# A change to a kernel

A Trainium2 kernel in raw Bass. Each change is traced through the code before it is run; then its result is given, and at the end why.

## The inputs

The reference program's inputs, by name, type and shape:

~~~text
x: float32 [128, 32, 256]
ctx_1024: float32 [128, 257, 256]
L0_xattn_Wq: float32 [256, 256]
L0_xattn_bq: float32 [256]
L0_xattn_Wk: float32 [256, 256]
L0_xattn_bk: float32 [256]
L0_xattn_Wv: float32 [256, 256]
L0_xattn_bv: float32 [256]
L0_xattn_Wo: float32 [256, 256]
L0_xattn_bo: float32 [256]
L0_attn_q_w: float32 [256, 256]
L0_attn_q_b: float32 [256]
L0_attn_k_w: float32 [256, 256]
L0_attn_k_b: float32 [256]
L0_attn_v_w: float32 [256, 256]
L0_attn_v_b: float32 [256]
L0_attn_o_w: float32 [256, 256]
L0_attn_o_b: float32 [256]
L0_attn_qn_scale: float32 [256]
L0_attn_kn_scale: float32 [256]
L0_ffn_gate_w: float32 [256, 8]
L0_ffn_gate_b: float32 [8]
L0_ffn_w1: float32 [8, 256, 1024]
L0_ffn_b1: float32 [8, 1024]
L0_ffn_w2: float32 [8, 1024, 256]
L0_ffn_b2: float32 [8, 256]
~~~

## The kernel

This version passes the check below. Parts that the changes do not touch are left out, as marked.

~~~python
from contextlib import ExitStack
import numpy as np
import concourse.bass as bass
from concourse import mybir
F32 = mybir.dt.float32
F32R = mybir.dt.float32r
BF16 = mybir.dt.bfloat16
I32 = mybir.dt.int32
ALU = mybir.AluOpType
ACT = mybir.ActivationFunctionType
AX = mybir.AxisListType
P = 128
B, L, D = 128, 32, 256
S = 257
SM = 256
H, HD = 16, 16
C = D // P
TB = P // L
T = B * L // P
HH = H // C
MT = H * L // P
E, CAP, F = 8, 160, 1024
FT = F // P
CR = CAP - P
ROW = 2 * D + 2
SCALE = 1.0 / np.sqrt(HD)
# ... lines 27 to 33 left out
def constants():
# ... lines 35 to 51 left out
    put("token", (E * CAP + p)[:, None])
    put("mhalf", -0.5)
    put("sentinel", 0.0)
# ... lines 55 to 60 stand in the diff
def floor0(count):
    return max(count, 0)
def build(nc, a, out):
    ctx = ExitStack()
    with ctx:
        def sb(name, shape, dt=F32):
            return ctx.enter_context(nc.sbuf_tensor(name, shape, dt))
# ... lines 68 to 72 left out
        wq, wk, wv, wo, av, ao = (sb(n, [P, C, D]) for n in ("wq", "wk", "wv", "wo", "av", "ao"))
        aqk = sb("aqk", [P, C, 2 * D])
        gw = sb("gw", [P, C, E])
        const = sb("const", [P, NCONST])
        wk_p, wv_p, av_p = (sb(n, [P, 2, C, D], F32R) for n in ("wk_p", "wv_p", "av_p"))
        b_qz = sb("b_qz", [P, C, 2])
        aqk_p = sb("aqk_p", [P, 2, C, 2 * D], F32R)
# ... lines 80 to 84 left out
        r_qk = sb("r_qk", [P, 2 * D])
        r_g = sb("r_g", [P, E])
        ctxT = sb("ctxT", [P, 2, C, 2, S])
# ... lines 88 to 97 left out
        att = sb("att", [P, C, P])
        xr, x1, x1b, y1, sq = (sb(n, [P, D]) for n in ("xr", "x1", "x1b", "y1", "sq"))
        y1T_p = sb("y1T_p", [P, 2, C, P], F32R)
        qk, qkc, qks = sb("qk", [P, 2 * D]), sb("qkc", [P, 2 * D]), sb("qks", [P, 2 * D])
        qkT = sb("qkT", [P, 2 * C, P])
        qbd2 = sb("qbd2", [P, C, HH, P])
        v2a = sb("v2a", [P, H, HD + 1])
        th, tabs, sneg = (sb(n, [P, 2 * D]) for n in ("th", "tabs", "sneg"))
        ssum, rsum2 = sb("ssum", [P, H]), sb("rsum2", [P, H])
        att2n, att2 = sb("att2n", [P, D]), sb("att2", [P, C, P])
        row = sb("row", [P, ROW])
        y2T = sb("y2T", [P, C, P])
# ... lines 110 to 113 left out
        msq, mse, rrms = sb("msq", [P, 1]), sb("mse", [P, 1]), sb("rrms", [P, 1])
        logit, lm, nlm, ex, se = (sb(n, [P, w]) for n, w in (("logit", E), ("lm", 1), ("nlm", 1), ("ex", E), ("se", 1)))
        eqr, top, oh = sb("eqr", [P, E]), sb("top", [P, 1]), sb("oh", [P, E], BF16)
# ... lines 117 to 124 stand in the diff
        ffb = sb("ffb", [P, E * (FT + C)])
        b1 = ffb[:, 0:E * FT].rearrange("p (e t) -> p e t", e=E)
        b2 = ffb[:, E * FT:E * (FT + C)].rearrange("p (e c) -> p e c", e=E)
# ... lines 128 to 134 left out
        score = ps("score", [P, MT, 512])
        kps, vps = ps("kps", [P, 2 * SM]), ps("vps", [P, C, D])
        shared = ps("shared", [P, 512])
        gather = ps("gather", [P, C, 2, P])
        sh_c = shared[:, 0:C * P].rearrange("p (c n) -> p c n", c=C)
        spare = score[:, 1, 0:C * P]
# ... lines 141 to 147 stand in the diff
            pt_done pta_evac ptb_evac pv_done ext_step
            xrb_done o1_ps x1_step x1_done x1_pow y1_done sq_done rms_step rrms_done x1b_done y1t_ps
# ... lines 150 to 156 stand in the diff
            settled""".split()
        s = {n: sem(n) for n in names}
        ctx_in = [sem("ctx_in0"), sem("ctx_in1")]
        block = ctx.enter_context(nc.Block())
        def settle(eng):
            eng.sem_inc(s["settled"], 1)
        def load_paired(eng, dst, src, done):
            for n in range(C):
                for e in range(C):
# ... lines 166 to 175 stand in the diff
            return k["sin"].rearrange("p (d o) -> p d o", o=2)[:, :, o].unsqueeze(1).to_broadcast([P, 2 * H, HD // 2])
        def once(t, n=0):
            return t == n
        def norms_ahead(i):
            return i <= T - 3
        @block.sync
        def _(sp):
            def load_ctx(t, r):
                sp.wait_ge(s["ctx_parts"], floor0(TB * (t - 1) + 2 * r + 2))
# ... lines 185 to 218 left out
            def body(i, half):
# ... lines 220 to 239 left out
                if s1:
                    if once(i, 1):
                        sp.wait_ge(s["zeroed"], 1)
                    sp.wait_ge(s["qkT_done"], i)
                    send_diag(lambda h: qkT[HD * h:HD * (h + 1), 0:C, :],
                              lambda h: qbd2[HD * h:HD * (h + 1), :, h, :], "qbd2_in")
                if i <= T - 3:
                    load_ctx(i + 2, 1)
# ... lines 248 to 256 stand in the diff
                sp.dma_start(b_[:, r, :], slots[bass.ds(CAP * e + P, CR), columns]).then_inc(s[f"{done}{r}"], 16)
            for r in range(2):
# ... lines 259 to 261 left out
            for i in range(0, E // 2 - 1):
                for r in range(2):
                    e = 2 * i + r
                    sp.wait_ge(s["dt_ps"], e + 1)
# ... lines 266 to 279 left out
        def _(pe):
            mm = nc.tensor.matmul
# ... lines 282 to 291 left out
                    last = nc.tensor.transpose(sh_c[:, c], xn[:, c * P:(c + 1) * P], k["ident"])
# ... lines 293 to 342 left out
            def transpose_probs(t, j, c):
                pe.wait_ge(s["norm_done"], 2 * (TB * t + j) + c + 1)
                for g in range(2):
                    for n in range(2):
                        at = n * HH * L + g * P
# ... lines 348 to 350 left out
            def weighted_values(t, j):
                b = TB * t + j
                pe.wait_ge(s["v_evac"], b + 1)
                if j == 0:
                    pe.wait_ge(s["ext_step"], floor0(2 * t))
                for c in range(C):
                    pe.wait_ge(s["ptb_evac" if c else "pta_evac"], b + 1)
                    for g in range(4):
                        for n in range(2):
                            last = mm(gather[32 * g:32 * g + 32, c, :, j * L:(j + 1) * L],
                                      vv[:, b_slot(j), n, c * P + 32 * g:c * P + 32 * g + 32],
# ... lines 362 to 371 stand in the diff
                for c in range(C):
                    last = nc.tensor.transpose(to[:, c], x[:, c * P:(c + 1) * P], k["ident"])
                last.then_inc(s[done], 1)
            def project_qk(t):
# ... lines 376 to 383 left out
            def project_v2(t, lo, hi):
                pe.wait_ge(s["y1T_parts"], t + 1)
                steps = [(c, x, y) for c in range(C) for x, y in PASSES]
                for c, x, y in steps[lo:hi]:
                    last = mm(spare, y1T_p[:, x, c, :], av_p[:, y, c, :],
                              start=(c, x) == (0, LO), stop=(c, y) == (C - 1, LO))
                if hi == 6:
                    last.then_inc(s["v2_ps"], 1)
            def transpose_qk(t):
                pe.wait_ge(s["rope_done"], t + 1)
# ... lines 394 to 409 stand in the diff
                        pe.wait_ge(s["zeroed"], 2)
# ... lines 411 to 424 stand in the diff
                pe.wait_ge(s["seen_done"], t + 1)
# ... lines 426 to 435 stand in the diff
            turn("xnT_done", 1)
            transpose_queries(0)
# ... lines 438 to 445 left out
            def body(i, half):
                q, xa, s1, s2 = stages(i)
                t1, t2 = i - 1, i - 2
                t3 = (t2 - 1) if i >= 3 else None
                between = {
                    (0, 1): s2 and (lambda: (turn("relu_done", t2 + 1), scores2(t2))),
# ... lines 452 to 458 stand in the diff
                                     s1 and (spare_free(xa, i, 1), transpose_rows(y1, "y1_done", t1, "y1t_ps", spare_c)),
                                     t3 is not None and (spare_free(xa, i, 1, 1), positions(t3))),
                    (1, 4): s2 and (lambda: self_values(t2, range(11, H))),
# ... lines 462 to 468 stand in the diff
                    (3, 3): s1 and (lambda: (spare_free(xa, i, 3), project_v2(t1, 0, 2))),
                    (3, 4): lambda: (s1 and project_v2(t1, 2, 6), s2 and (turn("logit_done", t2 + 1), gate(t2))),
# ... lines 471 to 474 left out
                for j in range(TB):
# ... lines 476 to 491 left out
                    short(j, 4)
                    if xa:
# ... lines 494 to 505 stand in the diff
            turn("dt_evac", 0)
            def transpose_dispatched(i, r):
# ... lines 508 to 511 left out
                    nc.tensor.transpose(dps[:, c, 0:P], y_a[:, r, c * P:(c + 1) * P], k["ident"])
# ... lines 513 to 521 left out
                    nc.tensor.transpose(kps[:, c * P:(c + 1) * P], eo[:, c, 0:P], k["ident"])
                    last = nc.tensor.transpose(vps[0:CR, 0, c * P:(c + 1) * P], eo[:, c, P:CAP], k["ident"])
# ... lines 524 to 559 left out
        def _(act):
# ... lines 561 to 569 left out
            def copy_rows(dst, src, ready, t, done):
                act.wait_ge(s[ready], t + 1)
                af(dst, src, ACT.Copy).then_inc(s[done], 1)
# ... lines 573 to 592 left out
            def keys(t, r, c):
# ... lines 594 to 596 left out
                af(kT[:, r, c, :, 0:SM], kps[:, :].rearrange("p (j s) -> p j s", j=2), ACT.Identity, bias=b_k[:, c:c + 1],
                   scale=1.0).then_inc(s["k_evac"], 1)
# ... lines 599 to 610 left out
            def probsT(t, j):
                b = TB * t + j
                if j == 2:
                    act.wait_ge(s["pt_done"], 2 * b + 1)
                    af(probT[:, 0, :, :].rearrange("p n x -> p (n x)"), score[:, 0, :], ACT.Copy).then_inc(s["pta_evac"], 1)
                act.wait_ge(s["pt_done"], 2 * b + 2)
                af(probT[:, 1, :, :].rearrange("p n x -> p (n x)"), score[:, 2, :], ACT.Copy).then_inc(s["ptb_evac"], 1)
            def rows_hi(t):
                act.wait_ge(s["y1t_ps"], t + 1)
                act.wait_ge(s["v2_ps"], t)
                af(y1T_p[:, HI], spare_c, ACT.Copy).then_inc(s["y1T_hi"], 1)
            def squares(t):
# ... lines 623 to 633 stand in the diff
            def sigmoid_exp(t):
                act.wait_ge(s["relu_done"], t + 1)
                af(sneg[:, :], sneg[:, :], ACT.Exp, scale=float(-SCALE)).then_inc(s["sneg_exp"], 1)
            def gate_exp(t):
                act.wait_ge(s["logit_done"], t + 1)
                act.wait_ge(s["route_step"], floor0(4 * t))
                af(ex[:, :], logit[:, :], ACT.Exp, bias=nlm[:, 0:1], scale=1.0, accum_out=se[:, 0:1]).then_inc(s["ex_done"], 1)
# ... lines 641 to 658 left out
            def body(i, half):
                q, xa, s1, s2 = stages(i)
                t1, t2 = i - 1, i - 2
                for j in range(TB):
# ... lines 663 to 697 left out
                    if j == 0 and s2:
                        sigmoid_abs(t2)
                    if xa:
# ... lines 701 to 712 stand in the diff
                for f in range(FT):
                    if f % 3 == 0:
                        act.wait_ge(s["h_ps"], 3 * e + f // 3 + 1)
                    af(hid[:, f, :], hps[f // 3][:, f % 3, :], ACT.Gelu_apprx_tanh,
                       bias=b1[:, bass.ds(e, 1), f:f + 1].rearrange("p a b -> p (a b)"), scale=1.0).then_inc(s["hid_done"], 1)
# ... lines 718 to 721 left out
        def _(dve):
# ... lines 723 to 739 left out
            def norm_x(t):
                dve.wait_ge(s["xq_in"], 16 * (t + 1))
                norm_stats(xq[:, :], "q", "xn_stat", 3 * t)
                dve.wait_ge(s["xn_pow"], t)
                v.tensor_scalar(ve["q"][:, :], mv["q"][:, 1:2], 1e-5, None, ALU.add).then_inc(s["xn_stat"], 1)
# ... lines 745 to 778 left out
                v.tensor_copy(probT[:, 0, :, :].rearrange("p n x -> p (n x)"), score[:, 0, :]).then_inc(s["pta_evac"], 1)
# ... lines 780 to 789 left out
                v.scalar_tensor_tensor(att[:, :, :], gather[:, :, 1, :], k["odd"], att[:, :, :], ALU.mult, ALU.add
                                       ).then_inc(s["ext_step"], 1)
# ... lines 792 to 796 left out
            def residual1(t):
                dve.wait_ge(s["o1_ps"], t + 1)
                dve.wait_ge(s["xrb_done"], t + 1)
                dve.wait_ge(s["x1b_done"], t)
                v.tensor_tensor(x1[:, :], shared[:, 0:D], xr[:, :], ALU.add).then_inc(s["x1_step"], 1)
            def residual1_stats(t):
                dve.wait_ge(s["x1_step"], 3 * t + 1)
                v.bn_stats(stat["1"][:, :], x1[:, :]).then_inc(s["x1_step"], 1)
            def residual1_mean(t):
                dve.wait_ge(s["x1_step"], 3 * t + 2)
                settle(dve)
                v.bn_aggr(mv["1"][:, :], stat["1"][:, :]).then_inc(s["x1_step"], 1)
                dve.wait_ge(s["x1_step"], 3 * t + 3)
                v.tensor_scalar(ve["1"][:, :], mv["1"][:, 1:2], 1e-5, None, ALU.add).then_inc(s["x1_done"], 1)
            def norm1(t):
                dve.wait_ge(s["x1_pow"], t + 1)
                v.tensor_scalar(y1[:, :], x1[:, :], mv["1"][:, 0:1], rstd["1"][:, 0:1], ALU.subtract, ALU.mult
                                ).then_inc(s["y1_done"], 1)
            def rows_lo(t):
                dve.wait_ge(s["y1T_hi"], t + 1)
                v.tensor_tensor(y1T_p[:, LO], spare_c, y1T_p[:, HI].bitcast(F32), ALU.subtract).then_inc(s["y1T_parts"], 1)
# ... lines 818 to 829 left out
            def rope_add(t):
                dve.wait_ge(s["qkc_done"], t + 1)
                dve.wait_ge(s["qks_done"], t + 1)
                v.tensor_tensor(qk[:, :], qkc[:, :], qks[:, :], ALU.add).then_inc(s["rope_done"], 1)
            def evac_v2(t):
                dve.wait_ge(s["v2_ps"], t + 1)
                v.tensor_tensor(v2a[:, :, 0:HD], spare.rearrange("p (h d) -> p h d", d=HD),
                                r_v2[:, :].rearrange("p (h d) -> p h d", d=HD), ALU.add).then_inc(s["v2_done"], 1)
            def sigmoid_product(t):
# ... lines 839 to 862 stand in the diff
                dve.wait_ge(s["x2_step"], 3 * t + 2)
                settle(dve)
# ... lines 865 to 878 stand in the diff
            def choose(t):
                dve.wait_ge(s["route_step"], 4 * t + 2)
# ... lines 881 to 891 stand in the diff
                dve.wait_ge(s["cum_ps"], t + 1)
                dve.wait_ge(s["oh_done"], t + 1)
                v.tensor_tensor(cumoh[:, :], counts, oh[:, :], ALU.mult).then_inc(s["cum_read"], 1)
                v.tensor_tensor(seen[:, :], seen[:, :], oh[:, :], ALU.add).then_inc(s["seen_done"], 1)
                dve.wait_ge(s["cum_read"], t + 1)
                v.tensor_reduce(pos[:, :], cumoh[:, :], AX.X, ALU.add).then_inc(s["pos_done"], 1)
            v.memset(qbd2[:], 0.0).then_inc(s["zeroed"], 1)
# ... lines 899 to 925 left out
            def body(i, half):
# ... lines 927 to 994 left out
                if s2:
                    norm2(t2)
# ... lines 997 to 1014 stand in the diff
                dve.wait_ge(s["dt_ps"], e + 1)
                dve.wait_ge(s["h_ps"], floor0(3 * e))
# ... lines 1017 to 1045 left out
        def _(pool):
            g = nc.gpsimd
            def power(n, ready, count, t, done):
                pool.wait_ge(s[ready], count)
                g.tensor_tensor(rstd[n][:, :], ve[n][:, :], k["mhalf"], ALU.pow).then_inc(s[done], 1)
            def residual_bias(t):
                pool.wait_ge(s["xr_in"], 16 * (t + 1))
                g.tensor_tensor(xr[:, :], xr[:, :], r_o[:, :], ALU.add).then_inc(s["xrb_done"], 1)
            def rms(t):
                pool.wait_ge(s["sq_done"], t + 1)
                settle(pool)
                g.tensor_scalar(mse[:, :], msq[:, :], 1e-8, None, ALU.add).then_inc(s["rms_step"], 1)
                pool.wait_ge(s["rms_step"], t + 1)
                g.tensor_tensor(rrms[:, :], mse[:, :], k["mhalf"], ALU.pow).then_inc(s["rrms_done"], 1)
            def residual_bias2(t):
                pool.wait_ge(s["y1_done"], t + 1)
                pool.wait_ge(s["x2_step"], floor0(3 * (t - 1) + 1))
                g.tensor_tensor(x1b[:, :], x1[:, :], r_o2[:, :], ALU.add).then_inc(s["x1b_done"], 1)
# ... lines 1064 to 1092 stand in the diff
                pool.wait_ge(s["route_step"], 4 * (t + 1))
                settle(pool)
# ... lines 1095 to 1101 stand in the diff
                t1, t2 = i - 1, i - 2
                if once(i):
                    power("q", "xn_stat", 6, 1, "xn_pow")
# ... lines 1105 to 1111 left out
                if s2:
                    power("2", "x2_done", t2 + 1, t2, "x2_pow")
                if norms_ahead(i):
# ... lines 1115 to 1123 stand in the diff
                    settle(pool)
                    for rows, res in ((x_a, fa), (x_b, fb)):
                        g.indirect_dma_start(out=out, out_offset=bass.IndirectOffsetOnAxis(
# ... lines 1127 to 1129 left out
def kernel(x, ctx_1024, L0_xattn_Wq, L0_xattn_bq, L0_xattn_Wk, L0_xattn_bk, L0_xattn_Wv, L0_xattn_bv, L0_xattn_Wo,
# ... lines 1131 to 1135 left out
    ctxT = np.asarray(ctx_1024).transpose(2, 0, 1)
# ... lines 1137 to 1154 left out
~~~

## The check

Each version is built for the chip and then run in the instruction-level simulator with its race detector on. The run must end, and the outputs must be finite and agree with the reference within bounds. A version can fail by a data race, a semaphore race, a deadlock, NaN or inf, wrong values, a read of memory that it has not written, or a refusal by the build. The simulator fills memory that was never written with NaN and refuses most reads of bytes that still belong to an earlier tile. The race detector takes semaphore waits and drains, with what follows from them, as order. Queue order serves between TensorE's matmuls and transposes, except in the row-tile case below; on another engine it does not order a compute instruction's write after an earlier compute instruction's read, whatever the distance. It also counts as data races, when nothing orders them, two engines on one PSUM bank and 32-partition quadrant, reads included; two matmuls from different row tiles of one tiling mode into one bank and quadrant; and two Pool instructions in which different Q7 cores both read or both write the same 16 partitions, the cores being counted from each operand's start partition. A wait on an engine's compute instruction covers its earlier compute instructions. Most reads of SBUF or PSUM bytes last written under another tensor's name are refused, padding included.

## Change 1, to the kernel above

~~~diff
--- before.py
+++ after.py
@@ -55,6 +55,7 @@
     t[:, CONST["sentinel"][0]] = np.full(P, 1 << 20, np.int32).view(np.float32)
     return t
 PASSES = ((1, 0), (0, 0), (0, 1))
+HOLDS = (8, 3, 0, 5, 2, 4, 2, 3, 24)
 HI, LO = 0, 1
 def paired(x):
     return x.rearrange("p (m e x) -> p e m x", m=4, e=C)
@@ -117,8 +118,7 @@
         seen = sb("seen", [P, E], BF16)
         cumoh, pos = sb("cumoh", [P, E]), sb("pos", [P, 1])
         first, slot, off, kept, slotf = (sb(n, [P, 1]) for n in ("first", "slot", "off", "kept", "slotf"))
-        away, token = sb("away", [P, 1]), sb("token", [P, 1])
-        sloti = sb("sloti", [P, 1], I32)
+        sloti, sloti_a, sloti_z = (sb(n, [P, 1], I32) for n in ("sloti", "sloti_a", "sloti_z"))
         w1 = sb("w1", [P, 2, C, F])
         w2 = sb("w2", [P, 2, FT, D])
         ffb_rows = sb("ffb_rows", [E * (FT + C), P])
@@ -141,7 +141,12 @@
         spare2_c = score[:, 3, 0:C * P].rearrange("p (c n) -> p c n", c=C)
         spare_c = spare.rearrange("p (c n) -> p c n", c=C)
         counts = score[:, 3, C * P:C * P + E]
-        sh_heads = shared[:, 0:H * (HD + 1)].rearrange("p (h d) -> p h d", d=HD + 1)
+        sh_heads, k_heads = (x[:, 0:H * (HD + 1)].rearrange("p (h d) -> p h d", d=HD + 1) for x in (shared, kps))
+        A, Z = T - 2, T - 1
+        half_c = score[:, 2, 0:P]
+        last_c = vps[:, 0, :].rearrange("p (c n) -> p c n", c=C)
+        halves2 = shared[:, 0:D], score[:, 2, 0:D]
+        row_z = ctxT[:, 0, 0].rearrange("p j s -> p (j s)")
         names = """const_in wq_in wkv_in weights_in bf_consts scaled zeroed last_in nlast_done bk_done vlast_done last_ps
             xq_in bq_in xr_in xn_stat xn_pow xn_done qt_ps xnT_done q_ps qT_done bq_done
             k_done k_evac v_done v_evac s_done max_done exp_done rsum_done norm_done
@@ -150,7 +155,7 @@
             qk_ps qk_done qkc_done qks_done rope_done v2_ps v2_done qkt_ps qkT_done qbd2_in s2_ps sig_flat
             pv2_ps ssum_step att2n_done at2_ps att2_done o2_ps x2_step x2_done x2_pow y2_done x2_out
             y2t_ps y2T_done g_ps route_step logit_done ex_done oh_done cum_ps pos_step cum_read seen_done pos_done
-            slot_step slot_done sent slots_init slots_zero away_done top_done
+            slot_step slot_done sent slots_init slots_zero top_done qbd_act qbd_dve sloti_done
             th_done relu_done tabs_done sneg_exp
             y_in0 y_in1 x_in0 x_in1 w1_in0 w1_in1 w2_in0 w2_in1 ffb_in ffb_ps ffb_done wk_in wv_in dt_ps dt_evac h_ps hid_done eo_ps eo_done et_ps fin_done fin_out0 fin_out1
             wparts_hi wparts_done ctx_hi ctx_parts y1T_hi y1T_parts
@@ -166,10 +171,10 @@
                     eng.dma_start(dst[:, n, e * P:(e + 1) * P].rearrange("p (m x) -> p m x", m=4),
                                   paired(src[n * P:(n + 1) * P, :])[:, e]).then_inc(s[done], 16)
         def tiles(body):
-            for i in range(T + 2):
+            for i in range(T):
                 body(i, i % 2)
         def stages(i):
-            return i <= T - 2, i <= T - 1, 1 <= i <= T, 2 <= i
+            return i <= T - 2, i <= T - 1, 1 <= i, 2 <= i
         def pairs(x):
             return x[:, :].rearrange("p (h d o) -> p h d o", d=HD // 2, o=2)
         def sines(o):
@@ -248,9 +253,13 @@
                 if once(i, 2):
                     load_experts()
                 if s2:
-                    sp.wait_ge(s["x2_done"], i - 1)
-                    sp.dma_start(out[bass.ds(P * (i - 2), P), :], row[:, D:2 * D]).then_inc(s["x2_out"], 16)
+                    store_x2(i - 2, row)
+            def store_x2(t, src):
+                sp.wait_ge(s["x2_done"], t + 1)
+                sp.dma_start(out[bass.ds(P * t, P), :], src[:, D:2 * D]).then_inc(s["x2_out"], 16)
             tiles(body)
+            store_x2(A, row)
+            store_x2(Z, row_z)
             sp.wait_ge(s["sent"], 16 * T)
             def load_rows(e, r, a_, b_, columns, done):
                 sp.dma_start(a_[:, r, :], slots[bass.ds(CAP * e, P), columns]).then_inc(s[f"{done}{r}"], 16)
@@ -362,10 +371,10 @@
                                       probT[:, c, n, 2 * L * g:2 * L * (g + 1)].rearrange("p (h q) -> p h q", h=2),
                                       start=n == 0, stop=n == 1)
                 last.then_inc(s["pv_done"], 1)
-            def project_out(x, w, ready, count, t, done):
+            def project_out(x, w, ready, count, done, to=shared):
                 pe.wait_ge(s[ready], count)
                 for c in range(C):
-                    last = mm(shared[:, 0:D], x[:, c, :], w[:, c, :], start=c == 0, stop=c == C - 1)
+                    last = mm(to[:, 0:D], x[:, c, :], w[:, c, :], start=c == 0, stop=c == C - 1)
                 last.then_inc(s[done], 1)
             def transpose_rows(x, ready, t, done, to):
                 pe.wait_ge(s[ready], t + 1)
@@ -394,16 +403,16 @@
                 for c in range(2 * C):
                     last = nc.tensor.transpose(shared[:, c * P:(c + 1) * P], qk[:, c * P:(c + 1) * P], k["ident"])
                 last.then_inc(s["qkt_ps"], 1)
-            def scores2(t):
-                pe.wait_ge(s["qbd2_in"], 16 * HH * (t + 1))
+            def scores2(t, to=shared):
+                pe.wait_ge(s["qbd2_in"], 16 * HH * min(t + 1, Z))
                 for c in range(C):
                     for j in range(TB):
-                        last = mm(shared[32 * j:32 * j + 32, c * D:(c + 1) * D], qkT[:, C + c, 32 * j:32 * j + 32],
+                        last = mm(to[32 * j:32 * j + 32, c * D:(c + 1) * D], qkT[:, C + c, 32 * j:32 * j + 32],
                                   qbd2[:, c, :, 32 * j:32 * j + 32], start=True, stop=True)
                 last.then_inc(s["s2_ps"], 1)
-            def self_values(t, heads):
+            def self_values(t, heads, to=shared, bank="shared", ends=(H - 1,)):
                 if heads[0] == 0:
-                    turn("att2n_done", t + 1)
+                    turn("att2n_done", t + len(ends), bank)
                     pe.wait_ge(s["sig_flat"], t + 1)
                     pe.wait_ge(s["v2_done"], t + 1)
                     if once(t):
@@ -411,14 +420,14 @@
                 for h in heads:
                     for j in range(TB):
                         rows = slice(32 * j, 32 * j + 32)
-                        last = mm(shared[rows, h * (HD + 1):(h + 1) * (HD + 1)], th[rows, h * L:(h + 1) * L], v2a[rows, h, :],
+                        last = mm(to[rows, h * (HD + 1):(h + 1) * (HD + 1)], th[rows, h * L:(h + 1) * L], v2a[rows, h, :],
                                   start=True, stop=True)
-                if heads[-1] == H - 1:
+                if heads[-1] in ends:
                     last.then_inc(s["pv2_ps"], 1)
-            def gate(t):
+            def gate(t, to=shared):
                 pe.wait_ge(s["y2T_done"], t + 1)
                 for c in range(C):
-                    last = mm(shared[:, 0:E], y2T[:, c, :], gw[:, c, :], start=c == 0, stop=c == C - 1)
+                    last = mm(to[:, 0:E], y2T[:, c, :], gw[:, c, :], start=c == 0, stop=c == C - 1)
                 last.then_inc(s["g_ps"], 1)
             def positions(t):
                 pe.wait_ge(s["oh_done"], t + 1)
@@ -426,10 +435,10 @@
                 pe.wait_ge(s["bf_consts"], 2)
                 mm(counts, tri_bf[:, :], oh[:, :], start=True, stop=False)
                 mm(counts, ones_bf[:, :], seen[:, :], start=False, stop=True).then_inc(s["cum_ps"], 1)
-            reader = ["const_in", 16]
-            def turn(sem_name, count):
-                pe.wait_ge(s[reader[0]], reader[1])
-                reader[:] = sem_name, count
+            reader = {"shared": ("const_in", 16), "kps": ("k_evac", C * B // 2)}
+            def turn(sem_name, count, bank="shared"):
+                pe.wait_ge(s[reader[bank][0]], reader[bank][1])
+                reader[bank] = sem_name, count
             def spare_free(xa, t, j, c=0):
                 if xa:
                     pe.wait_ge(s["exp_done"], 2 * (TB * t + j) + c + 1)
@@ -452,7 +461,7 @@
                     (0, 2): once(i) and (lambda: (turn("vlast_done", C), last_rows())),
                     (0, 3): xa and (lambda: keys(i, 1, 1, 0, 1)),
                     (0, 4): s1 and (lambda: (turn("x1_step", 3 * t1 + 1),
-                                             project_out(att, wo, "ext_step", 2 * t1 + 2, t1, "o1_ps"))),
+                                             project_out(att, wo, "ext_step", 2 * t1 + 2, "o1_ps"))),
                     (1, 0): q and (lambda: (turn("xnT_done", i + 2), transpose_queries(i + 1))),
                     (1, 1): s2 and (lambda: self_values(t2, range(0, 6))),
                     (1, 2): lambda: (s2 and self_values(t2, range(6, 11)),
@@ -462,7 +471,7 @@
                     (2, 0): s1 and (lambda: (turn("qk_done", t1 + 1), project_qk(t1))),
                     (2, 1): s2 and (lambda: (spare_free(xa, i, 2), transpose_rows(att2n, "att2n_done", t2, "at2_ps", spare_c))),
                     (2, 4): s2 and (lambda: (turn("x2_step", 3 * t2 + 1),
-                                             project_out(att2, ao, "att2_done", t2 + 1, t2, "o2_ps"))),
+                                             project_out(att2, ao, "att2_done", t2 + 1, "o2_ps"))),
                     (3, 0): s1 and (lambda: (turn("qkT_done", t1 + 1), transpose_qk(t1))),
                     (3, 1): q and (lambda: (turn("qT_done", i + 2), project_queries(i + 1))),
                     (3, 2): s2 and (lambda: (spare_free(xa, i, 3, 1), transpose_rows(row, "y2_done", t2, "y2t_ps", spare2_c))),
@@ -494,12 +503,82 @@
                         weighted_values(i, j)
             def transpose_biases():
                 pe.wait_ge(s["ffb_in"], 32)
-                pe.wait_ge(s["k_evac"], C * B // 2)
+                pe.wait_ge(s["v_evac"], B)
                 n = E * (FT + C)
-                nc.tensor.transpose(kps[:, 0:n], ffb_rows[:, :], k["ident"][0:n, 0:n]).then_inc(s["ffb_ps"], 1)
+                nc.tensor.transpose(vps[:, 1, 0:n], ffb_rows[:, :], k["ident"][0:n, 0:n]).then_inc(s["ffb_ps"], 1)
+            def transpose_half(c0, to, count):
+                pe.wait_ge(s["rope_done"], count)
+                for c in range(C):
+                    last = nc.tensor.transpose(to[c], qk[:, (c0 + c) * P:(c0 + c + 1) * P], k["ident"])
+                last.then_inc(s["qkt_ps"], 1)
+            def transpose_chunk(x, c, ready, count, to, done):
+                pe.wait_ge(s[ready], count)
+                nc.tensor.transpose(to[:, c], x[:, c * P:(c + 1) * P], k["ident"]).then_inc(s[done], 1)
+            def hold(n):
+                for _ in range(n):
+                    mm(score[:, 0, :], wk_p[:, HI, 0, 0:P], aqk_p[:, HI, 0, :], start=True, stop=True)
+            def drain():
+                turn("relu_done", A + 1, "kps")
+                scores2(A, kps)
+                transpose_biases()
+                pe.wait_ge(s["pta_evac"], B)
+                pe.wait_ge(s["ptb_evac"], B)
+                turn("x1_step", 3 * Z + 1)
+                project_out(att, wo, "ext_step", 2 * Z + 2, "o1_ps")
+                hold(HOLDS[0])
+                pe.wait_ge(s["v2_done"], A + 1)
+                transpose_rows(y1, "y1_done", Z, "y1t_ps", spare_c)
+                self_values(A, range(0, 6), kps, "kps")
+                turn("qk_done", Z + 2)
+                project_qk(Z)
+                self_values(A, range(6, 11), kps, "kps")
+                positions(A - 1)
+                hold(HOLDS[1])
+                pe.wait_ge(s["ffb_done"], 1)
+                transpose_half(0, (half_c, last_c[:, 1, :]), Z + 1)
+                self_values(A, range(11, H), kps, "kps")
+                project_v2(Z, 0, 6)
+                turn("qkT_done", Z + 1)
+                transpose_half(C, (sh_c[:, 0, :], sh_c[:, 1, :]), Z + 2)
+                hold(HOLDS[2])
+                pe.wait_ge(s["qbd_dve"], HH)
+                transpose_rows(att2n, "att2n_done", A, "at2_ps", last_c)
+                turn("relu_done", Z + 2)
+                pe.wait_ge(s["qbd_act"], HH)
+                for c in range(C):
+                    for j in range(TB):
+                        last = mm(halves2[c][32 * j:32 * j + 32, :], qkT[:, C + c, 32 * j:32 * j + 32],
+                                  qbd2[:, c, :, 32 * j:32 * j + 32], start=True, stop=True)
+                last.then_inc(s["s2_ps"], 1)
+                hold(HOLDS[3])
+                self_values(Z, range(0, 8), ends=(7, H - 1))
+                turn("x2_step", 3 * A + 1, "kps")
+                project_out(att2, ao, "att2_done", A + 1, "o2_ps", kps)
+                self_values(Z, range(8, H))
+                transpose_chunk(att2n, 0, "att2n_done", Z + 1, last_c, "at2_ps")
+                hold(HOLDS[4])
+                transpose_chunk(att2n, 1, "att2n_done", Z + 2, last_c, "at2_ps")
+                turn("x2_step", 3 * Z + 1)
+                for c in range(C):
+                    pe.wait_ge(s["att2_done"], Z + 1 + c)
+                    last = mm(shared[:, 0:D], att2[:, c, :], ao[:, c, :], start=c == 0, stop=c == C - 1)
+                last.then_inc(s["o2_ps"], 1)
+                transpose_rows(row, "y2_done", A, "y2t_ps", spare2_c)
+                hold(HOLDS[5])
+                turn("logit_done", A + 1, "kps")
+                gate(A, kps)
+                hold(HOLDS[6])
+                positions(A)
+                pe.wait_ge(s["y2T_done"], A + 1)
+                transpose_rows(row_z, "y2_done", Z, "y2t_ps", spare2_c)
+                turn("logit_done", Z + 1)
+                gate(Z)
+                hold(HOLDS[7])
+                pe.wait_ge(s["cum_read"], Z)
+                positions(Z)
+                hold(HOLDS[8])
             tiles(body)
-            transpose_biases()
-            positions(T - 1)
+            drain()
             hps = [score[:, m, 0:3 * CAP].rearrange("p (f n) -> p f n", f=3) for m in range(3)]
             dps = shared[:, 0:C * CAP].rearrange("p (c n) -> p c n", c=C)
             ops_ = score[:, 3, 0:C * CAP].rearrange("p (c n) -> p c n", c=C)
@@ -623,11 +702,11 @@
                 act.wait_ge(s["y1_done"], t + 1)
                 act.wait_ge(s["rms_step"], t)
                 af(sq[:, :], y1[:, :], ACT.Square, scale=float(1 / np.sqrt(D)), accum_out=msq[:, 0:1]).then_inc(s["sq_done"], 1)
-            def sigmoid_tanh(t):
+            def sigmoid_tanh(t, at=shared):
                 act.wait_ge(s["s2_ps"], t + 1)
                 act.wait_ge(s["pv2_ps"], t)
-                af(th[:, :], shared[:, :], ACT.Tanh, scale=float(SCALE / 2)).then_inc(s["th_done"], 1)
-                af(sneg[:, :], shared[:, :], ACT.Relu, scale=-1.0).then_inc(s["relu_done"], 1)
+                af(th[:, :], at[:, :], ACT.Tanh, scale=float(SCALE / 2)).then_inc(s["th_done"], 1)
+                af(sneg[:, :], at[:, :], ACT.Relu, scale=-1.0).then_inc(s["relu_done"], 1)
             def sigmoid_abs(t):
                 act.wait_ge(s["th_done"], t + 1)
                 af(tabs[:, :], th[:, :], ACT.Abs).then_inc(s["tabs_done"], 1)
@@ -701,12 +780,48 @@
                         probsT(i, j)
                     if j == 0 and s2:
                         sigmoid_exp(t2)
+            def query_blocks():
+                act.wait_ge(s["qkt_ps"], Z + 1)
+                act.wait_ge(s["s2_ps"], A + 1)
+                for h in range(HH):
+                    r = slice(32 * (h // 2), 32 * (h // 2) + 32)
+                    af(qbd2[r, 0, h, :], half_c[r], ACT.Copy, scale=k["odd" if h % 2 else "even"][r]
+                       ).then_inc(s["qbd_act"], 1)
+            def copy_chunk(dst, src, ready, count, done):
+                act.wait_ge(s[ready], count)
+                af(dst, src, ACT.Copy).then_inc(s[done], 1)
+            def drain():
+                gate_exp(A - 1)
+                sigmoid_tanh(A, kps)
+                sigmoid_abs(A)
+                sigmoid_exp(A)
+                act.wait_ge(s["ffb_ps"], 1)
+                af(ffb[:, :], vps[:, 1, 0:E * (FT + C)], ACT.Copy).then_inc(s["ffb_done"], 1)
+                rows_hi(Z)
+                squares(Z)
+                query_blocks()
+                copy_chunk(qkT[:, C:2 * C, :], sh_c, "qkt_ps", Z + 2, "qkT_done")
+                act.wait_ge(s["s2_ps"], T)
+                act.wait_ge(s["pv2_ps"], Z)
+                for c in range(C):
+                    act.wait_ge(s["relu_done"], Z + c)
+                    af(th[:, c * D:(c + 1) * D], halves2[c], ACT.Tanh, scale=float(SCALE / 2)).then_inc(s["th_done"], 1)
+                act.wait_ge(s["relu_done"], Z + 2)
+                af(sneg[:, :], sneg[:, :], ACT.Exp, scale=float(-SCALE)).then_inc(s["sneg_exp"], 1)
+                act.wait_ge(s["o2_ps"], A)
+                copy_rows(att2[:, :, :], last_c, "at2_ps", A, "att2_done")
+                act.wait_ge(s["o2_ps"], A + 1)
+                for c in range(C):
+                    copy_chunk(att2[:, c, :], last_c[:, c, :], "at2_ps", Z + 1 + c, "att2_done")
+                copy_rows(y2T[:, :, :], spare2_c, "y2t_ps", A, "y2T_done")
+                gate_exp(A)
+                act.wait_ge(s["g_ps"], A + 1)
+                copy_rows(y2T[:, :, :], spare2_c, "y2t_ps", Z, "y2T_done")
+                gate_exp(Z)
             tiles(body)
-            gate_exp(T - 1)
+            drain()
             hps = [score[:, m, 0:3 * CAP].rearrange("p (f n) -> p f n", f=3) for m in range(3)]
             af(gelu_table[:, :], k["ones"][:, 0:1], ACT.Gelu_apprx_tanh)
-            act.wait_ge(s["ffb_ps"], 1)
-            af(ffb[:, :], kps[:, 0:E * (FT + C)], ACT.Copy).then_inc(s["ffb_done"], 1)
             act.wait_ge(s["ffb_done"], 1)
             def hidden(e):
                 act.wait_ge(s["eo_ps"], e)
@@ -839,24 +954,27 @@
                 dve.wait_ge(s["sneg_exp"], t + 1)
                 dve.wait_ge(s["tabs_done"], t + 1)
                 v.scalar_tensor_tensor(th[:, :], tabs[:, :], 1.0, sneg[:, :], ALU.add, ALU.mult).then_inc(s["sig_flat"], 1)
-            def inverse2(t):
+            def inverse2(t, at=sh_heads):
                 dve.wait_ge(s["pv2_ps"], t + 1)
-                v.tensor_scalar(ssum[:, :], sh_heads[:, :, HD], 2e-8, None, ALU.add).then_inc(s["ssum_step"], 1)
+                v.tensor_scalar(ssum[:, :], at[:, :, HD], 2e-8, None, ALU.add).then_inc(s["ssum_step"], 1)
                 dve.wait_ge(s["ssum_step"], 2 * t + 1)
                 v.reciprocal(rsum2[:, :], ssum[:, :]).then_inc(s["ssum_step"], 1)
-            def weigh2(t):
+            def weigh2(t, at=sh_heads):
                 dve.wait_ge(s["ssum_step"], 2 * t + 2)
                 dve.wait_ge(s["at2_ps"], t)
-                v.tensor_tensor(att2n[:, :].rearrange("p (h d) -> p h d", d=HD), sh_heads[:, :, 0:HD],
+                v.tensor_tensor(att2n[:, :].rearrange("p (h d) -> p h d", d=HD), at[:, :, 0:HD],
                                 rsum2[:, :].unsqueeze(2).to_broadcast([P, H, HD]), ALU.mult).then_inc(s["att2n_done"], 1)
-            def residual2(t):
+            def residual2(t, at=shared, row=row):
                 dve.wait_ge(s["o2_ps"], t + 1)
                 if once(t):
                     dve.wait_ge(s["slots_zero"], 16 * (E * CAP // P))
-                dve.wait_ge(s["sent"], 16 * t)
-                dve.wait_ge(s["x2_out"], 16 * t)
-                v.tensor_tensor(row[:, D:2 * D], shared[:, 0:D], x1b[:, :], ALU.add).then_inc(s["x2_step"], 1)
-            def residual2_stats(t):
+                if t < Z:
+                    dve.wait_ge(s["sent"], 16 * t)
+                    dve.wait_ge(s["x2_out"], 16 * t)
+                else:
+                    dve.wait_ge(s["x1b_done"], T)
+                v.tensor_tensor(row[:, D:2 * D], at[:, 0:D], x1b[:, :], ALU.add).then_inc(s["x2_step"], 1)
+            def residual2_stats(t, row=row):
                 dve.wait_ge(s["x2_step"], 3 * t + 1)
                 v.bn_stats(stat["2"][:, :], row[:, D:2 * D]).then_inc(s["x2_step"], 1)
             def residual2_mean(t):
@@ -865,14 +983,14 @@
                 v.bn_aggr(mv["2"][:, :], stat["2"][:, :]).then_inc(s["x2_step"], 1)
                 dve.wait_ge(s["x2_step"], 3 * t + 3)
                 v.tensor_scalar(ve["2"][:, :], mv["2"][:, 1:2], 1e-5, None, ALU.add).then_inc(s["x2_done"], 1)
-            def norm2(t):
+            def norm2(t, row=row):
                 dve.wait_ge(s["x2_pow"], t + 1)
                 v.tensor_scalar(row[:, 0:D], row[:, D:2 * D], mv["2"][:, 0:1], rstd["2"][:, 0:1], ALU.subtract, ALU.mult
                                 ).then_inc(s["y2_done"], 1)
-            def logits(t):
+            def logits(t, at=shared):
                 dve.wait_ge(s["g_ps"], t + 1)
                 dve.wait_ge(s["ex_done"], t)
-                v.tensor_tensor(logit[:, :], shared[:, 0:E], r_g[:, :], ALU.add).then_inc(s["route_step"], 1)
+                v.tensor_tensor(logit[:, :], at[:, 0:E], r_g[:, :], ALU.add).then_inc(s["route_step"], 1)
                 dve.wait_ge(s["route_step"], 4 * t + 1)
                 v.tensor_reduce(lm[:, :], logit[:, :], AX.X, ALU.max).then_inc(s["route_step"], 1)
                 v.tensor_reduce(nlm[:, :], logit[:, :], AX.X, ALU.max, negate=True).then_inc(s["logit_done"], 1)
@@ -881,11 +999,11 @@
                 v.scalar_tensor_tensor(eqr[:, :], logit[:, :], lm[:, 0:1], k["rank"], ALU.is_equal, ALU.mult
                                        ).then_inc(s["route_step"], 1)
                 dve.wait_ge(s["route_step"], 4 * t + 3)
-                dve.wait_ge(s["slot_done"], t)
+                dve.wait_ge(s["slot_done"], min(t, A))
                 v.tensor_reduce(top[:, :], eqr[:, :], AX.X, ALU.max).then_inc(s["top_done"], 1)
                 dve.wait_ge(s["top_done"], t + 1)
                 v.tensor_scalar(oh[:, :], eqr[:, :], top[:, 0:1], None, ALU.is_equal).then_inc(s["oh_done"], 1)
-            def gate_weight(t):
+            def gate_weight(t, row=row):
                 dve.wait_ge(s["ex_done"], t + 1)
                 v.reciprocal(row[:, 2 * D:2 * D + 1], se[:, :]).then_inc(s["route_step"], 1)
             def position(t):
@@ -997,18 +1115,129 @@
                 if xa:
                     normalise(i, 3)
                     probsT(i, 3)
+                if norms_ahead(i):
+                    norm_x(i + 2)
                 if s1:
                     evac_v2(t1)
-                if norms_ahead(i):
-                    norm_x(i + 2)
                 if s2:
                     logits(t2)
                 if once(i):
                     setup_parts()
+            def half(x, g):
+                return x[:, g * D:(g + 1) * D]
+            def rotate_half(g):
+                def heads(x):
+                    return half(x, g).rearrange("p (h d) -> p h d", d=HD)
+                def pair(x, o):
+                    return half(x, g).rearrange("p (h d o) -> p h d o", d=HD // 2, o=2)[:, :, :, o]
+                def sine(o):
+                    return k["sin"].rearrange("p (d o) -> p d o", o=2)[:, :, o].unsqueeze(1).to_broadcast([P, H, HD // 2])
+                dve.wait_ge(s["qk_ps"], T)
+                dve.wait_ge(s["rrms_done"], T)
+                v.scalar_tensor_tensor(half(qk, g), half(shared, g), rrms[:, 0:1], half(r_qk, g), ALU.mult, ALU.add
+                                       ).then_inc(s["qk_done"], 1)
+                dve.wait_ge(s["qk_done"], T + g)
+                v.tensor_tensor(heads(qkc), heads(qk), k["cos"].unsqueeze(1).to_broadcast([P, H, HD]), ALU.mult
+                                ).then_inc(s["qkc_done"], 1)
+                for o in range(2):
+                    last = v.tensor_tensor(pair(qks, o), pair(qk, 1 - o), sine(o), ALU.mult)
+                last.then_inc(s["qks_done"], 1)
+                dve.wait_ge(s["qkc_done"], T + g)
+                dve.wait_ge(s["qks_done"], T + g)
+                v.tensor_tensor(half(qk, g), half(qkc, g), half(qks, g), ALU.add).then_inc(s["rope_done"], 1)
+            def query_blocks():
+                dve.wait_ge(s["qkt_ps"], T)
+                dve.wait_ge(s["s2_ps"], A + 1)
+                for h in range(HH):
+                    r = slice(32 * (h // 2), 32 * (h // 2) + 32)
+                    v.tensor_scalar(qbd2[r, 1, h, :], last_c[r, 1, :], k["odd" if h % 2 else "even"][r], None, ALU.mult
+                                    ).then_inc(s["qbd_dve"], 1)
+            def sigmoid_parts():
+                dve.wait_ge(s["s2_ps"], T)
+                dve.wait_ge(s["sig_flat"], Z)
+                for c in (1, 0):
+                    dve.wait_ge(s["th_done"], Z + 1 - c)
+                    v.tensor_scalar(sneg[:, c * D:(c + 1) * D], halves2[c], -1.0, 0.0, ALU.mult, ALU.max
+                                    ).then_inc(s["relu_done"], 1)
+                evac_v2(Z)
+                dve.wait_ge(s["th_done"], Z + 2)
+                v.scalar_tensor_tensor(tabs[:, :], th[:, :], -1.0, th[:, :], ALU.mult, ALU.max).then_inc(s["tabs_done"], 1)
+                dve.wait_ge(s["sneg_exp"], T)
+                dve.wait_ge(s["tabs_done"], T)
+                v.scalar_tensor_tensor(th[:, :], tabs[:, :], 1.0, sneg[:, :], ALU.add, ALU.mult).then_inc(s["sig_flat"], 1)
+            def weigh_half(c):
+                h = slice(HH * c, HH * (c + 1))
+                at = 2 * Z + 2 * c
+                dve.wait_ge(s["pv2_ps"], T + c)
+                v.tensor_scalar(ssum[:, h], sh_heads[:, h, HD], 2e-8, None, ALU.add).then_inc(s["ssum_step"], 1)
+                dve.wait_ge(s["ssum_step"], at + 1)
+                v.reciprocal(rsum2[:, h], ssum[:, h]).then_inc(s["ssum_step"], 1)
+                dve.wait_ge(s["ssum_step"], at + 2)
+                dve.wait_ge(s["at2_ps"], Z)
+                v.tensor_tensor(att2n[:, c * P:(c + 1) * P].rearrange("p (h d) -> p h d", d=HD), sh_heads[:, h, 0:HD],
+                                rsum2[:, h].unsqueeze(2).to_broadcast([P, HH, HD]), ALU.mult).then_inc(s["att2n_done"], 1)
+            def slot_base(t, row):
+                n = 6 * (t - A)
+                dve.wait_ge(s["top_done"], t + 1)
+                dve.wait_ge(s["slot_done"], A)
+                v.tensor_scalar(row[:, 2 * D + 1:ROW].bitcast(I32), k["token"], float(P * t - E * CAP), None, ALU.add
+                                ).then_inc(s["sloti_done"], 1)
+                v.tensor_scalar(slotf[:, :], top[:, :], -float(CAP), float(E * CAP - 1 - P * t), ALU.mult, ALU.add
+                                ).then_inc(s["sloti_done"], 1)
+                dve.wait_ge(s["sloti_done"], n + 2)
+                v.tensor_tensor(first[:, :], slotf[:, :], k["token"], ALU.subtract).then_inc(s["sloti_done"], 1)
+            def slot_number(t, to):
+                n = 6 * (t - A)
+                dve.wait_ge(s["pos_done"], t + 1)
+                dve.wait_ge(s["sloti_done"], n + 3)
+                v.tensor_tensor(off[:, :], first[:, :], pos[:, :], ALU.add).then_inc(s["sloti_done"], 1)
+                dve.wait_ge(s["sloti_done"], n + 4)
+                v.scalar_tensor_tensor(kept[:, :], pos[:, :], float(CAP), off[:, :], ALU.is_le, ALU.mult
+                                       ).then_inc(s["sloti_done"], 1)
+                dve.wait_ge(s["sloti_done"], n + 5)
+                v.scalar_tensor_tensor(to[:, :], kept[:, :], float(P * t), k["token"], ALU.add, ALU.add
+                                       ).then_inc(s["sloti_done"], 1)
+            def drain():
+                extract(Z)
+                choose(A - 1)
+                gate_weight(A - 1)
+                residual1(Z)
+                residual1_stats(Z)
+                residual1_mean(Z)
+                sigmoid_product(A)
+                norm1(Z)
+                rows_lo(Z)
+                rotate_half(0)
+                position(A - 1)
+                rotate_half(1)
+                query_blocks()
+                inverse2(A, k_heads)
+                weigh2(A, k_heads)
+                sigmoid_parts()
+                weigh_half(0)
+                residual2(A, kps)
+                residual2_stats(A)
+                weigh_half(1)
+                residual2_mean(A)
+                norm2(A)
+                residual2(Z, shared, row_z)
+                residual2_stats(Z, row_z)
+                residual2_mean(Z)
+                logits(A, kps)
+                choose(A)
+                norm2(Z, row_z)
+                slot_base(A, row)
+                gate_weight(A)
+                position(A)
+                slot_number(A, sloti_a)
+                logits(Z)
+                choose(Z)
+                slot_base(Z, row_z)
+                gate_weight(Z, row_z)
+                position(Z)
+                slot_number(Z, sloti_z)
             tiles(body)
-            choose(T - 1)
-            gate_weight(T - 1)
-            position(T - 1)
+            drain()
             dps = shared[:, 0:C * CAP]
             ops_ = score[:, 3, 0:C * CAP].rearrange("p (c n) -> p c n", c=C)
             def dispatched(e):
@@ -1064,29 +1293,26 @@
             def slot_numbers(t):
                 pool.wait_ge(s["top_done"], t + 1)
                 settle(pool)
-                g.tensor_scalar(first[:, :], top[:, :], -float(CAP), float(E * CAP - 1), ALU.mult, ALU.add
+                g.tensor_scalar(first[:, :], top[:, :], -float(CAP), float(E * CAP - 1 - P * t), ALU.mult, ALU.add
                                 ).then_inc(s["slot_step"], 1)
-                g.tensor_scalar(token[:, :], away[:, :], -float(E * CAP), None, ALU.add).then_inc(s["slot_step"], 1)
+                g.tensor_scalar(slotf[:, :], k["token"], float(P * t - E * CAP), None, ALU.add).then_inc(s["slot_step"], 1)
                 pool.wait_ge(s["slot_step"], 7 * t + 2)
+                g.tensor_copy(row[:, 2 * D + 1:ROW].bitcast(I32), slotf[:, :]).then_inc(s["slot_step"], 1)
+                g.tensor_tensor(slot[:, :], first[:, :], k["token"], ALU.subtract).then_inc(s["slot_step"], 1)
+                pool.wait_ge(s["slot_step"], 7 * t + 4)
                 pool.wait_ge(s["pos_done"], t + 1)
-                settle(pool)
-                g.tensor_copy(row[:, 2 * D + 1:ROW].bitcast(I32), token[:, :]).then_inc(s["slot_step"], 1)
-                g.tensor_tensor(slot[:, :], first[:, :], pos[:, :], ALU.add).then_inc(s["slot_step"], 1)
-                pool.wait_ge(s["slot_step"], 7 * t + 4)
-                g.tensor_tensor(off[:, :], slot[:, :], away[:, :], ALU.subtract).then_inc(s["slot_step"], 1)
+                g.tensor_tensor(off[:, :], slot[:, :], pos[:, :], ALU.add).then_inc(s["slot_step"], 1)
                 pool.wait_ge(s["slot_step"], 7 * t + 5)
                 settle(pool)
                 g.tensor_scalar(kept[:, :], pos[:, :], float(CAP), off[:, 0:1], ALU.is_le, ALU.mult).then_inc(s["slot_step"], 1)
                 pool.wait_ge(s["slot_step"], 7 * t + 6)
-                g.tensor_tensor(slotf[:, :], kept[:, :], away[:, :], ALU.add).then_inc(s["slot_step"], 1)
+                g.tensor_tensor(slotf[:, :], kept[:, :], k["token"], ALU.add).then_inc(s["slot_step"], 1)
                 pool.wait_ge(s["slot_step"], 7 * t + 7)
                 pool.wait_ge(s["sent"], 16 * t)
                 settle(pool)
-                g.tensor_copy(sloti[:, :], slotf[:, :]).then_inc(s["slot_done"], 1)
-                g.tensor_scalar(away[:, :], away[:, :], float(P), None, ALU.add).then_inc(s["away_done"], 1)
+                g.tensor_scalar(sloti[:, :], slotf[:, :], float(P * t), None, ALU.add).then_inc(s["slot_done"], 1)
                 pool.wait_ge(s["slot_done"], t + 1)
-                pool.wait_ge(s["away_done"], t + 2)
-            def send(t):
+            def send(t, sloti=sloti, row=row):
                 if once(t):
                     pool.wait_ge(s["slots_zero"], 16 * (E * CAP // P))
                 pool.wait_ge(s["y2_done"], t + 1)
@@ -1095,7 +1321,6 @@
                 g.indirect_dma_start(out=slots, out_offset=bass.IndirectOffsetOnAxis(sloti[:, 0:1], 0), in_=row[:, :],
                                      in_offset=None, bounds_check=E * CAP - 1, oob_is_err=False).then_inc(s["sent"], 16)
             pool.wait_ge(s["const_in"], 16)
-            g.tensor_copy(away[:, :], k["token"]).then_inc(s["away_done"], 1)
             power("q", "xn_stat", 3, 0, "xn_pow")
             def body(i, half):
                 q, xa, s1, s2 = stages(i)
@@ -1115,9 +1340,21 @@
                     power("q", "xn_stat", 3 * (i + 3), i + 2, "xn_pow")
                 if s1:
                     residual_bias2(t1)
+            def drain():
+                residual_bias(Z)
+                power("1", "x1_done", Z + 1, Z, "x1_pow")
+                rms(Z)
+                slot_numbers(A - 1)
+                send(A - 1)
+                power("2", "x2_done", A + 1, A, "x2_pow")
+                residual_bias2(Z)
+                power("2", "x2_done", Z + 1, Z, "x2_pow")
+                pool.wait_ge(s["sloti_done"], 6)
+                send(A, sloti_a)
+                pool.wait_ge(s["sloti_done"], 12)
+                send(Z, sloti_z, row_z)
             tiles(body)
-            slot_numbers(T - 1)
-            send(T - 1)
+            drain()
             for i in range(0, E // 2):
                 for r in range(2):
                     pool.wait_ge(s["fin_done"], 2 * i + r + 1)
~~~

### Trace

1. Hunks in order (T=32, A=30, Z=31, B=128, HH=8).
- `HOLDS` added; `away`, `token` removed; `sloti_a`, `sloti_z` added.
- New views: `k_heads` (kps), `half_c` (score bank 2), `last_c` (vps), `halves2` (shared, score bank 2), `row_z` (inside `ctxT`); sems `qbd_act`, `qbd_dve`, `sloti_done`.
- `tiles` runs i=0..31; iterations 32 and 33 move into hand-written drains.
- SP: `store_x2(A,row)`, `store_x2(Z,row_z)`.
- PE: target parameters, `turn` per bank, biases go to `vps[:,1]`, `hold` matmuls into score bank 0, drain.
- ACT, DVE: drains, half-wise rope and sigmoid, slot arithmetic on DVE.
- Pool: slot arithmetic without `away`; drain.

2. End of the loop. At i=31, s1 covers tile 30, s2 tile 29, `positions` tile 28. So `y1_done`, `rope_done`, `qkt_ps`, `qkT_done`, `v2_ps`=31; `s2_ps`, `pv2_ps`, `relu_done`, `th_done`, `att2n_done`, `g_ps`=30; `cum_ps`=29. The SP body at i=31 sends tile 30: `qbd2_in`=16·8·31, which equals `min(t+1, Z)` at t=30.

3. Bank kps. First `turn` waits `k_evac>=128`; `scores2(A,kps)` makes `s2_ps`=31. ACT `sigmoid_tanh(A,kps)` gives `relu_done`=31, and `self_values(A)` waits on it through `turn`. DVE `inverse2`/`weigh2` wait `pv2_ps>=31`, raised at head 15. `project_out(...,kps)` waits `att2n_done>=31`; `gate(A,kps)` waits `x2_step>=91`. The expert-phase transposes into kps follow `positions(A)`, whose `oh_done>=31` comes after `logits(A,kps)`.

4. Bank shared. The reader leaving the loop is `logit_done` 30. Chain: `o1_ps` → `residual1` (`x1_step` 94) → `project_qk(Z)` → two `rotate_half` reads (`qk_done` 32, 33) → `transpose_half(C)` waits 33 → ACT copy (`qkT_done` 32) → scores wait 32 → `self_values(Z)` waits `relu_done>=33`.
 Do ACT and DVE collide on `halves2`? ACT c=0 reads shared (`relu_done>=31`), `th_done`=32. DVE c=1 (`th_done>=31`) reads bank 2, `relu_done`=32. ACT c=1 waits 32; DVE c=0 waits `th_done>=32`. Each bank has one reader at a time.

5. Heads 0–7 and 8–15 of tile Z share one bank. `self_values(Z, range(0, 8), ends=(7, H - 1))` raises `pv2_ps` to 32 after head 7. DVE `weigh_half(0)` waits `pv2_ps>=32` and reads `sh_heads[:, 0:8, HD]`, then `sh_heads[:, h, 0:HD]`, on all four quadrants of shared; its last instruction raises `att2n_done` to 32.
 What holds PE's `self_values(Z, range(8, H))`, which writes columns 136..271 of shared? Its `heads[0]` is 8, so it has no wait of its own. Before it stand `turn("x2_step",91,"kps")`, which waits `att2n_done>=31` (`weigh2(A)`), and `project_out`, which waits `att2_done>=31`. That increment is ACT's `copy_rows(att2, last_c, "at2_ps", A)`, after `at2_ps>=31` and ACT's exp of `sneg`; neither follows from `weigh_half(0)`. The first PE wait on `att2n_done>=32` is `transpose_chunk(att2n, 0, ...)`, after heads 8–15. In the other direction, `weigh_half(0)` does not wait `pv2_ps>=33`.
 So PE writes and DVE reads one bank and quadrant with no order either way. The Trainium skill, "PSUM — Partial Sum Buffer", states that disjoint columns of one bank and quadrant still collide. This holds if `shared = ps("shared", [P, 512])` in fp32 is one 2 KiB bank, as its shape gives.

6. Can timing hide it? ACT's `att2` copy comes soon after the exp, so `att2_done`=31 arrives before `sig_flat`=32. PE runs `project_out` straight after head 7 and then heads 8–15, while DVE starts `weigh_half(0)` on the same increment. The accesses overlap or are adjacent, with no wait between them; the pair is unordered on every schedule.

7. Is an earlier fault met? Bank vps (`[P,2,256]` fp32, one bank): biases written after `v_evac>=128`, but `weighted_values` reads `vv`, not vps. ACT copies (`ffb_done`); `transpose_half(0)` waits `ffb_done>=1`. DVE `query_blocks` reads `last_c` after `qkt_ps>=32`; `transpose_rows(att2n,A,last_c)` waits `qbd_dve>=8`. Later `transpose_chunk(0)` follows `att2_done>=31`. A second suspicion: ACT `copy_chunk` c=0 reads `last_c[:,0]` at `at2_ps>=32` while PE `transpose_chunk(1)` writes `last_c[:,1]` after only `att2n_done>=33`. `weigh_half(1)` follows `residual2(A)` (`o2_ps>=31`), not `att2_done>=32`. Same bank, no order: a second conflict, later than step 5.

8. Score banks. Bank 0: `hold` follows `pta_evac>=128`. Bank 2: `half_c` written after `ptb_evac>=128`, read by ACT after `qkt_ps>=32`, rewritten after `qbd_act>=8`. Bank 1: `transpose_rows(y1,Z)` waits `v2_done>=31`; `project_v2(Z)` waits `y1T_parts>=32`. Bank 3: `positions(29)` against ACT's read of `spare2_c` for tile 29: `oh_done>=30` follows `gate(29)`, which follows `y2T_done`. `positions(A)` follows `oh_done>=31`, likewise. `transpose_rows(row_z,...)` comes right after `positions(A)` with waits `y2T_done>=31` and `y2_done>=32`. DVE `position(A)` reads `counts` after `norm2(Z)`, so `y2_done`=32 does not cover it; `cum_read>=31` is waited only later. This is a third same-bank conflict, later again.

9. `qbd2` rewrite. ACT and DVE wait `s2_ps>=31`, covering the read by `scores2(A)`, which itself waited on the DMAs. Slices start at partitions 0, 32, 64, 96 for all operands. `k["even"]` is defined, if at all, in lines left out.

10. Rope halves. `qk` writes follow `qk_ps>=32`, which covers `transpose_qk(30)`. Half 1 touches columns 256..511 while PE reads 0..255 from SBUF. The final add overwrites `half(qk,g)` after `qkc_done`, `qks_done` ≥ 32+g. The `r_qk` formula matches lines left out.

11. `row_z` is 514 floats of `ctxT`, same tensor name. `residual2(Z)` waits `o2_ps>=32`; the last `ctxT` readers are in lines left out. All 514 columns are written before `send(Z)`, which waits `sloti_done>=12`, `y2_done`, `route_step>=128`. `x1b` order: `residual_bias2(Z)` waits `x2_step>=91`; `residual2(Z)` waits `x1b_done>=32`.

12. Slot arithmetic. With away = 1280+p+128t: new off = −160·top+1279−128t−token+pos, the old value; final = kept+token+128t. Pool's `slotf` reuse: the copy is counted in `7t+4`. The row write now precedes the `pos_done` wait, but `top_done` follows `residual2(t)`, which waited `sent>=16t`. In the drain `residual2(A)` waits `sent>=480`, so `send(29)`; that needs `position(29)`, earlier on DVE, and no cycle forms. `slot_base(Z)` follows `logits(Z)` without a wait on `sloti_done` for `slotf`/`first` of tile A; a possible late write-after-read.

13. Deadlock. `self_values(A,0..5)` needs `sig_flat`=31 (after `residual1_mean(Z)`, before `norm1`); `project_qk`, `rotate_half(0)` and `rms(Z)` chain forward. No cycle appears up to step 5.

14. Ranking. First and certain: step 5, PE heads 8–15 against `weigh_half(0)` in bank shared. After it: vps (step 7) and score bank 3 (step 8), the same kind. A build refusal from new operands is not shown by the printed lines. The forecast is a PSUM bank data race in the drain.

Verdict before the run: it fails with a data race (chance of passing: 6 in 100).

### Result

The version failed with a data race.

~~~text
PsumBankConflict: PSUM bank conflict (core 0): DVE READ(shared) and the earlier PE WRITE(shared) both use PSUM bank 6, partitions 0-31, and nothing orders them: the earlier instruction is PE instruction #9834 and engine DVE is only synchronized with PE instructions through #9827.
Prior Instruction I-13085 :  PE Matmult out=[dt.float32@shared_set+153:[[512, 32], [1, 17]]] in=[dt.float32@v2a_set+153:[[272, 32], [1, 17]], dt.float32@th_set+288:[[512, 32], [1, 32]]] start_tensor_calc=True stop_tensor_calc=True tile_size=(32, 32) tile_position=(0, 0) 
Current Instruction I-22364 : DVE TensorScalarPtr wait:S[pv2_ps]>=32 out=[dt.float32@ssum_set:[[16, 128], [1, 8]]] in=[dt.float32@shared_set+16:[[512, 128], [17, 8]], 0.00000002] op0=AluOpType.add reverse0=False op1=AluOpType.bypass reverse1=False apply_transpose=False is_tensor_scalar_addr=False is_scalar_tensor_tensor=False is_tensor_tensor_scan=False negate_second_output=False  update:S[ssum_step]++1
~~~

## Trying a fix

Step 5: PE #9834 is head 9 of `self_values(Z, range(8, H))` (153 = 9·17), DVE the `ssum` read in `weigh_half(0)`, synchronized through #9827. PE must first wait `att2n_done` 32. Steps 7 and 8 need `att2_done` 32 before chunk 1, `cum_read` 31 before `row_z`.

~~~diff
--- before.py
+++ after.py
@@ -555,7 +555,9 @@
                 turn("x2_step", 3 * A + 1, "kps")
                 project_out(att2, ao, "att2_done", A + 1, "o2_ps", kps)
+                pe.wait_ge(s["att2n_done"], Z + 1)
                 self_values(Z, range(8, H))
                 transpose_chunk(att2n, 0, "att2n_done", Z + 1, last_c, "at2_ps")
                 hold(HOLDS[4])
+                pe.wait_ge(s["att2_done"], Z + 1)
                 transpose_chunk(att2n, 1, "att2n_done", Z + 2, last_c, "at2_ps")
                 turn("x2_step", 3 * Z + 1)
@@ -571,9 +573,9 @@
                 positions(A)
                 pe.wait_ge(s["y2T_done"], A + 1)
+                pe.wait_ge(s["cum_read"], Z)
                 transpose_rows(row_z, "y2_done", Z, "y2t_ps", spare2_c)
                 turn("logit_done", Z + 1)
                 gate(Z)
                 hold(HOLDS[7])
-                pe.wait_ge(s["cum_read"], Z)
                 positions(Z)
                 hold(HOLDS[8])
~~~

Each wait puts the PE write after the last read of its bank. None closes a cycle: `weigh_half(0)` needs only head 7 and `at2_ps` 31, ACT's chunk 0 needs `o2_ps` 31 and `at2_ps` 32, and `position(A)` needs work that PE issued earlier. No counter changes its total. The remaining risk is a hidden fault in the drain, mostly the reuse of `ctxT` by `row_z` or an order that rests on left-out lines. Chance of passing: 80 in 100.

The patched version passed the check.

The run confirms that the four edits together pass; it was not made on a chip, and the waits for steps 7 and 8 were tested by no run alone. The patch cures the fault. It gives up the overlap of heads 8–15 with `weigh_half(0)`; heads 8–15 in `score[:, 2, :]`, with `weigh_half(1)` reading them there, would keep it.

## Why change 1 failed

The rule that decides is one engine at a time per PSUM bank and quadrant, disjoint columns included. The check states it, and the Trainium skill, "PSUM — Partial Sum Buffer", agrees: on trn2 such an overlap raises a collision error and readers mostly get wrong data. A run on a chip in which the two overlap in time would meet that error (not run). Before the change, `pv2_ps` rose only after head 15, so `inverse2` read a finished bank.

The trace in hindsight. The forecast was right. Step 5 decided it, naming both sides, and the message confirms that they share one bank. Step 12 is false in "a possible late write-after-read": `slot_number(A, sloti_a)` waits on DVE for `sloti_done` 3, covering the read of `slotf`, and 4, covering the read of `first`, before `slot_base(Z, row_z)`. Step 6's "`att2_done`=31 arrives before `sig_flat`=32" was a timing guess that no wait enforces; the fault does not need it. Steps 9, 10 and 11 rested on left-out lines (`k["even"]`, the loop's `r_qk` formula, the `ctxT` readers). The build accepted the new operands. The conflicts of steps 7 and 8 were not reached in the failing run, and the patched version puts a wait before both writes.

To carry over. When a matmul group is split so that a semaphore releases the reader after the first part, check whether the remaining matmuls write the same PSUM bank and quadrant; disjoint columns do not make that safe without a wait or a second bank.
